# A change to a kernel

A Trainium2 kernel in raw Bass. Each change is traced through the code before it is run; then its result is given, and at the end why.

## The inputs

From the reference program:

~~~python
kernel_name = 'mk_macaron_d1_jaxref_r8_828cc2'
~~~

The reference program's inputs, by name, type and shape:

~~~text
L0_attn_x: float32 [2, 1024, 128]
L0_attn_W_q: float32 [128, 128]
L0_attn_W_k: float32 [128, 128]
L0_attn_W_v: float32 [128, 128]
L0_attn_W_o: float32 [128, 128]
L0_ffn_w_gate: float32 [352, 128]
L0_ffn_w_up: float32 [352, 128]
L0_ffn_w_down: float32 [128, 352]
~~~

## The kernel

This version passes the check below. Parts that the changes do not touch are left out, as marked.

~~~python
from contextlib import ExitStack
import numpy as np
import concourse.bass as bass
from concourse import mybir
ALU = mybir.AluOpType
ACT = mybir.ActivationFunctionType
AX = mybir.AxisListType
F32 = mybir.dt.float32
BF16 = mybir.dt.bfloat16
U32 = mybir.dt.uint32
I32 = mybir.dt.int32
P = 128
B, L, D = 2, 1024, 128
NT = L // P
H, DH = 16, 8
F = 352
QB = 16
G = 4
NG = H // G
FP = 88
FJ = 2 * F // FP
FK = [128, 128, F - 256]
QT = NT // 2
QC = QT * P
SLOTS = 2
PAD = 3
NS = 2
HR = 3 * DH
KR = 3 * HR
KS = KR + 3
RT = H * HR // P
LOADS = 5
VG = G * DH
VB = NG * NT * VG
EPS = 1e-5
SM_SCALE = 1.0 / float(np.sqrt(DH))
NORM_LIMIT = 28.0 * 2.0 / SM_SCALE
PRED = float(np.float32(1.0 - 2.0 ** -24))
EXP_BITS = 0x7F800000
HALF_BIT = 0x00400000
class Chain:
    def __init__(self, engine, sem):
        self.engine, self.sem, self.before, self.n = engine, sem, 0, 0
        engine.sem_clear(sem)
    def wait(self, lane=0):
        if self.n:
            self.engine.wait_ge(self.sem, self.before + lane + 1)
    def step(self, lanes, op):
        for k, lane in enumerate(lanes):
            self.wait(k)
            op(lane).then_inc(self.sem, 1)
        self.before, self.n = self.n, self.n + len(lanes)
def program(nc, x, wgu, wd, wqkv, wo, rope, ident, ident16, ones16, out):
    ctx = ExitStack()
    with ctx:
        def sb(name, shape, dt=F32):
            return ctx.enter_context(nc.sbuf_tensor(name, shape, dt))
        def sem(name):
            return ctx.enter_context(nc.semaphore(name))
        parts_dram = nc.dram_tensor("parts_dram", [2, B * H * HR, L], BF16, kind="Internal").ap()
        shift_dram = nc.dram_tensor("shift_dram", [3, B * H, L], BF16, kind="Internal").ap()
        X = sb("X", [P, (PAD + B * NT + 2) * D])
        wgu_sb = sb("wgu_sb", [FP, FJ * D])
        wd_sb = sb("wd_sb", [P, F])
        wguT = sb("wguT", [P, 2 * F])
        wdT = sb("wdT", [P, 3, D])
        wqkv_sb = sb("wqkv_sb", [P, 3 * D])
        wo_sb = sb("wo_sb", [P, D])
        rope_sb = sb("rope_sb", [P, NT * 16])
        id32 = sb("id32", [P, P])
        id16 = sb("id16", [P, P], BF16)
        minus_half = sb("minus_half", [P, 1])
        eps = sb("eps", [P, 1])
        one = sb("one", [P, 1])
        wt0 = sb("wt0", [P, FJ * D])
        wt1 = sb("wt1", [P, FJ * D])
        wscale = sb("wscale", [P, 2, 64])
        stats = sb("stats", [P, NS, 6])
        moments = sb("moments", [P, NS, 2])
        rstd = sb("rstd", [P, NS, 2])
        bscale = sb("bscale", [P, NS, 2, 32])
        xn = sb("xn", [P, NS, D])
        stats2 = sb("stats2", [P, NS, 6])
        moments2 = sb("moments2", [P, NS, 2])
        rstd2 = sb("rstd2", [P, NS, 2])
        xn2 = sb("xn2", [P, NS, D])
        magic_a = sb("magic_a", [P, NS, D])
        bscale_a = sb("bscale_a", [P, NS, 2, D // QB])
        magic = sb("magic", [P, NS, F])
        xT = sb("xT", [P, NS, D])
        xT2 = sb("xT2", [P, NS, D])
        th = sb("th", [P, NS, F])
        hq = sb("hq", [P, NS, F])
        hT = sb("hT", [P, NS, 3, D])
        qk_cos = sb("qk_cos", [P, NS, 2 * D])
        qk_sin = sb("qk_sin", [P, NS, 2 * D])
        rest = sb("rest", [P, NS, 2 * D])
        parts = sb("parts", [P, NS, 2 * NG, 3, DH, G], BF16)
        shift16 = sb("shift16", [P, NS, H], BF16)
        partsT = sb("partsT", [P, B * NT, 2 * RT, P], BF16)
        shiftT = sb("shiftT", [H, B * NT, P], BF16)
        zeros16 = sb("zeros16", [B * H, L], BF16)
        norms = sb("norms", [P, B * NT, 2 * H])
        A_stage = sb("A_stage", [P, NS, D])
        V = sb("V", [P, B * VB])
        Kop = [sb(f"Kop{i}", [KS, G, L], BF16) for i in range(2)]
        Qop = [sb(f"Qop{i}", [KS, G, L], BF16) for i in range(2)]
        Vop = [sb(f"Vop{i}", [P, NT, G, 32]) for i in range(2)]
        prob = sb("prob", [P, 2, G, QC])
        Osb = sb("Osb", [P, 2, QC])
        rden = sb("rden", [P, 2, 4 * G])
        A = sb("A", [P, B * NT * D])
        norm_max = sb("norm_max", [P, B])
        norm_top = sb("norm_top", [1, B])
        by_maximum = sb("by_maximum", [1, B], I32)
        row_max = sb("row_max", [P, G, NT])
        row_max16 = sb("row_max16", [P, 3, G, NT], BF16)
        ps = [ctx.enter_context(nc.psum_tensor(f"ps{i}", [P, 2, 512], F32)) for i in range(4)]
        x_loaded = [sem(f"x_loaded{b}") for b in range(B)]
        w_loaded, const_loaded = sem("w_loaded"), sem("const_loaded")
        w_chain, wq_ready, wT_psum, wT_copied = sem("w_chain"), sem("wq_ready"), sem("wT_psum"), sem("wT_copied")
        consts_set = sem("consts_set")
        a_chain, b_chain, c_chain, d_chain = sem("a_chain"), sem("b_chain"), sem("c_chain"), sem("d_chain")
        xn_ready = sem("xn_ready")
        moments_ready, rstd_chain, rstd_ready = sem("moments_ready"), sem("rstd_chain"), sem("rstd_ready")
        xq_ready, xqT_psum, xqT_ready = sem("xq_ready"), sem("xqT_psum"), sem("xqT_ready")
        g_ready = sem("g_ready")
        u_ready, gu_used = sem("u_ready"), sem("gu_used")
        th_ready, hq_ready, hT_psum = sem("th_ready"), sem("hq_ready"), sem("hT_psum")
        hT_ready, y_ready = sem("hT_ready"), sem("y_ready")
        x_updated = sem("x_updated")
        moments2_ready, rstd2_ready = sem("moments2_ready"), sem("rstd2_ready")
        xn2_ready, xn2T_psum, xn2T_ready = sem("xn2_ready"), sem("xn2T_psum"), sem("xn2T_ready")
        qkv_ready = sem("qkv_ready")
        qk_ready, v_copied = sem("qk_ready"), sem("v_copied")
        split_chain, last_split_chain, parts_ready = sem("split_chain"), sem("last_split_chain"), sem("parts_ready")
        partsT_psum, partsT_ready, parts_stored = sem("partsT_psum"), sem("partsT_ready"), sem("parts_stored")
        ops_loaded, vop_ready = [sem("ops_loaded0"), sem("ops_loaded1")], sem("vop_ready")
        scores_ready, probs_ready, pv_done = sem("scores_ready"), sem("probs_ready"), sem("pv_done")
        o_copied, oT_psum, o_chain, attn_ready = sem("o_copied"), sem("oT_psum"), sem("o_chain"), sem("attn_ready")
        aT_psum, aT_ready, ao_ready = sem("aT_psum"), sem("aT_ready"), sem("ao_ready")
        out_stored = sem("out_stored")
        zeros_ready, rstd2_chain, staged = sem("zeros_ready"), sem("rstd2_chain"), sem("staged")
        squares_ready, norms_ready = sem("squares_ready"), sem("norms_ready")
        norm_max_ready, norm_maxT_psum = sem("norm_max_ready"), sem("norm_maxT_psum")
        norm_top_ready, choice_ready = sem("norm_top_ready"), sem("choice_ready")
        head_loaded = [sem(f"head_loaded{b}") for b in range(B)]
        head_scores = [sem(f"head_scores{b}") for b in range(B)]
        head_maxima = [sem(f"head_maxima{b}") for b in range(B)]
        head_split, head_stored = [sem(f"head_split{b}") for b in range(B)], [sem(f"head_stored{b}") for b in range(B)]
        head_chain = sem("head_chain")
        block = ctx.enter_context(nc.Block())
        def tile(at):
            return bass.ds(at * D, D)
        def place(at):
            return bass.ds((at + (PAD - 1)) * D, D)
        def copy_on(engine, out, in_):
            return engine.copy(out, in_) if engine is nc.scalar else engine.tensor_copy(out, in_)
        def quantise(v, chain, lanes, between=None):
            def blocks(t):
                return t.rearrange("p (b k) -> p b k", k=QB)
            def wide(a):
                return a.unsqueeze(2).to_broadcast([a.shape[0], a.shape[1], QB])
            chain.step(lanes, lambda a: v.tensor_reduce(a[2], blocks(a[0]), AX.X, ALU.max, apply_absolute_value=True))
            chain.step(lanes, lambda a: v.tensor_scalar(a[2], a[2], 1.0 / 6.0, a[6], ALU.mult, ALU.max))
            chain.step(lanes, lambda a: v.reciprocal(a[3], a[2]))
            if between:
                between()
            chain.step(lanes, lambda a: v.tensor_tensor(blocks(a[4]), blocks(a[0]), wide(a[3]), ALU.mult))
            chain.step(lanes, lambda a: v.tensor_scalar(a[5].bitcast(U32), a[4].bitcast(U32), EXP_BITS, HALF_BIT,
                                                        ALU.bitwise_and, ALU.bitwise_or))
            chain.step(lanes, lambda a: v.tensor_scalar(a[5], a[5], 1.5, 2.0 ** 22, ALU.max, ALU.mult))
            chain.step(lanes, lambda a: v.scalar_tensor_tensor(out=a[4], in0=a[4], scalar=PRED, in1=a[5],
                                                               op0=ALU.mult, op1=ALU.add))
            chain.step(lanes, lambda a: v.tensor_tensor(a[4], a[4], a[5], ALU.subtract))
            for k, a in enumerate(lanes):
                chain.wait(k)
                v.tensor_tensor(blocks(a[1]), blocks(a[4]), wide(a[2]), ALU.mult).then_inc(a[7], 1)
        def a_stats(v, at, s, between=None):
            c = Chain(v, a_chain)
            c.step([0], lambda _: v.bn_stats(stats[:, s, :], X[:, place(at)]))
            if between:
                between()
            c.wait()
            v.bn_aggr(moments[:, s, :], stats[:, s, :]).then_inc(moments_ready, 1)
        def a_lane(s):
            return (xn[:, s, :], xn[:, s, :], bscale_a[:, s, 0, :], bscale_a[:, s, 1, :], xn[:, s, :], magic_a[:, s, :],
                    1e-12, xq_ready)
        def b_lane(s):
            n = F // QB
            return (th[:, s, :], hq[:, s, :], bscale[:, s, 0, 0:n], bscale[:, s, 1, 0:n], th[:, s, :], magic[:, s, :],
                    2e-12, hq_ready)
        def a_normalise(v, at, f, s):
            v.wait_ge(rstd_ready, f + 1)
            v.tensor_scalar(xn[:, s, :], X[:, place(at)], moments[:, s, 0:1], rstd[:, s, 1:2],
                            ALU.subtract, ALU.mult).then_inc(xn_ready, 1)
        def a_quantise(v, at, f, s):
            c = Chain(v, a_chain)
            a_normalise(v, at, f, s)
            v.wait_ge(xn_ready, f + 1)
            quantise(v, c, [a_lane(s)])
        def pool_rstd(g, f, s, m, r, stats_ready, chain, ready):
            g.wait_ge(stats_ready, f + 1)
            g.tensor_tensor(r[:, s, 0:1], m[:, s, 1:2], eps[:, :], ALU.add).then_inc(chain, 1)
            g.wait_ge(chain, f + 1)
            g.tensor_tensor(r[:, s, 1:2], r[:, s, 0:1], minus_half[:, :], ALU.pow).then_inc(ready, 1)
        def a_transpose(pe, f, s, bank):
            pe.wait_ge(xq_ready, f + 1)
            pe.transpose(bank[:, 0:P], xn[:, s, :], id32[:, :]).then_inc(xqT_psum, 1)
        def a_copy(e, f, s, bank):
            e.wait_ge(xqT_psum, f + 1)
            copy_on(e, xT[:, s, :], bank[:, 0:P]).then_inc(xqT_ready, 1)
        def a_gate(pe, f, s, bank):
            pe.wait_ge(xqT_ready, f + 1)
            pe.matmul(bank[:, 0:F], xT[:, s, :], wguT[:, 0:F], start=True, stop=True).then_inc(g_ready, 1)
        def a_up(pe, f, s, bank):
            pe.matmul(bank[:, 0:F], xT[:, s, :], wguT[:, F:2 * F], start=True, stop=True).then_inc(u_ready, 1)
        def b_tanh(a, f, s, bank):
            a.wait_ge(g_ready, f + 1)
            a.activation(th[:, s, :], bank[:, 0:F], ACT.Tanh, scale=0.5).then_inc(th_ready, 1)
        def b_products(v, c, f, s, banks):
            v.wait_ge(th_ready, f + 1)
            c.step([0], lambda _: v.scalar_tensor_tensor(out=th[:, s, :], in0=th[:, s, :], scalar=1.0,
                                                         in1=banks[:, 0, 0:F], op0=ALU.add, op1=ALU.mult))
            v.wait_ge(u_ready, f + 1)
            c.wait()
            v.tensor_tensor(th[:, s, :], th[:, s, :], banks[:, 1, 0:F], ALU.mult).then_inc(gu_used, 1)
        def b_quantise(v, f, s, between=None):
            c = Chain(v, a_chain)
            v.wait_ge(gu_used, f + 1)
            quantise(v, c, [b_lane(s)], between)
        def ab_quantise(v, f, s, f2, s2, between=None):
            c = Chain(v, a_chain)
            v.wait_ge(gu_used, f + 1)
            v.wait_ge(xn_ready, f2 + 1)
            quantise(v, c, [b_lane(s), a_lane(s2)], between)
        def b_transpose(pe, f, s, bank):
            pe.wait_ge(hq_ready, f + 1)
            for k, kk in enumerate(FK):
                last = pe.transpose(bank[0:kk, k * P:(k + 1) * P], hq[:, s, k * P:k * P + kk], id32[:, :])
            last.then_inc(hT_psum, 1)
        def b_copy(e, f, s, bank):
            e.wait_ge(hT_psum, f + 1)
            copy_on(e, hT[:, s, 0:2, :], bank[:, 0:2 * P].rearrange("p (k n) -> p k n", k=2)).then_inc(hT_ready, 1)
            copy_on(e, hT[0:FK[2], s, 2, :], bank[0:FK[2], 2 * P:3 * P]).then_inc(hT_ready, 1)
        def b_down(pe, f, s, bank):
            pe.wait_ge(hT_ready, 2 * f + 2)
            for k, kk in enumerate(FK):
                last = pe.matmul(bank[:, 0:D], hT[0:kk, s, k, :], wdT[0:kk, k, :], start=(k == 0), stop=(k == 2))
            last.then_inc(y_ready, 1)
        def b_residual(v, at, f, bank):
            v.wait_ge(y_ready, f + 1)
            return v.scalar_tensor_tensor(out=X[:, place(at)], in0=bank[:, 0:D], scalar=0.25, in1=X[:, place(at)],
                                          op0=ALU.mult, op1=ALU.add)
        def c_normalise(v, at, f, s, bank, between=(None, None)):
            c = Chain(v, c_chain)
            c.step([0], lambda _: b_residual(v, at, f, bank))
            if between[0]:
                between[0]()
            c.step([0], lambda _: v.bn_stats(stats2[:, s, :], X[:, place(at)]))
            if between[1]:
                between[1]()
            c.wait()
            v.bn_aggr(moments2[:, s, :], stats2[:, s, :]).then_inc(moments2_ready, 1)
        def c_apply(v, at, f, s):
            v.wait_ge(rstd2_ready, f + 1)
            v.tensor_scalar(xn2[:, s, :], X[:, place(at)], moments2[:, s, 0:1], rstd2[:, s, 1:2],
                            ALU.subtract, ALU.mult).then_inc(xn2_ready, 1)
        def c_transpose(pe, f, s, bank):
            pe.wait_ge(xn2_ready, f + 1)
            pe.transpose(bank[:, 0:P], xn2[:, s, :], id32[:, :]).then_inc(xn2T_psum, 1)
        def c_copy(e, f, s, bank):
            e.wait_ge(xn2T_psum, f + 1)
            copy_on(e, xT2[:, s, :], bank[:, 0:P]).then_inc(xn2T_ready, 1)
        def c_project(pe, f, s, bank):
            pe.wait_ge(xn2T_ready, f + 1)
            pe.matmul(bank[:, 0:3 * D], xT2[:, s, :], wqkv_sb[:, :], start=True, stop=True).then_inc(qkv_ready, 1)
# ... lines 278 to 283 left out
            def table(k, n):
                return rope_sb[:, bass.ds(t * 16 + k * half, n)].unsqueeze(1).to_broadcast([P, 2 * H, n])
# ... lines 286 to 294 left out
        def d_norms(v, i, f, s):
            v.wait_ge(squares_ready, f + 1)
            v.tensor_reduce(norms[:, bass.ds(i, 1), :].rearrange("p a h -> p (a h)"),
                            qk_sin[:, s, :].rearrange("p (h d) -> p h d", d=DH), AX.X, ALU.add).then_inc(norms_ready, 1)
        def d_squares(g, f, s):
            g.wait_ge(qk_ready, f + 1)
            g.tensor_tensor(qk_sin[:, s, :], qk_cos[:, s, :], qk_cos[:, s, :], ALU.mult).then_inc(squares_ready, 1)
        def d_split(g, i, f, s, between=None, later=None, chain=None):
            def part(k):
                return parts[:, s, :, k, :, :].rearrange("p g d h -> p g h d")
            def wide(t):
                return t[:, s, :].rearrange("p (g h d) -> p g h d", h=G, d=DH)
            c = Chain(g, chain or split_chain)
            c.step([0], lambda _: g.tensor_copy(part(0), wide(qk_cos)))
            if between:
                between()
            c.step([0], lambda _: g.tensor_tensor(wide(rest), wide(qk_cos), part(0), ALU.subtract))
            c.step([0], lambda _: g.tensor_copy(part(1), wide(rest)))
            if later:
                later()
            c.step([0], lambda _: g.tensor_tensor(wide(rest), wide(rest), part(1), ALU.subtract))
            c.wait()
            g.tensor_copy(part(2), wide(rest)).then_inc(parts_ready, 1)
# ... lines 318 to 320 left out
        def d_transpose(pe, f, s, bank):
            pe.wait_ge(parts_ready, 2 * f + 2)
            dst = bank.bitcast(BF16)
            rows = parts[:, s, :, :, :, :].rearrange("p g k d h -> p (g k d h)")
            for k in range(2 * RT):
                pe.transpose(dst[:, k * P:(k + 1) * P], rows[:, k * P:(k + 1) * P], id16[:, :])
            pe.transpose(dst[0:H, 2 * RT * P:(2 * RT + 1) * P], shift16[:, s, :], id16[:, :]).then_inc(partsT_psum, 1)
        def d_copy(a, i, f, bank):
            a.wait_ge(partsT_psum, f + 1)
            src = bank.bitcast(BF16)
            a.copy(partsT[:, bass.ds(i, 1), :, :].rearrange("p o k n -> p (o k) n"),
                   src[:, 0:2 * RT * P].rearrange("p (k n) -> p k n", n=P)).then_inc(partsT_ready, 1)
            a.copy(shiftT[:, bass.ds(i, 1), :].rearrange("p o n -> p (o n)"),
                   src[0:H, 2 * RT * P:(2 * RT + 1) * P]).then_inc(partsT_ready, 1)
        def d_store(sp, b, t, i):
            sp.wait_ge(partsT_ready, 2 * i + 2)
            cols = bass.ds(t * P, P)
            src = partsT[:, bass.ds(i, 1), :, :].rearrange("p o k n -> p (o k) n")
            for qk in range(2):
                dst = parts_dram[qk, bass.ds(b * (H * HR), H * HR), cols].rearrange("(k p) n -> p k n", p=P)
                sp.dma_start(dst, src[:, qk * RT:(qk + 1) * RT, :]).then_inc(parts_stored, 16)
            dst = shift_dram[0, bass.ds(b * H, H), cols]
            sp.dma_start(dst, shiftT[:, bass.ds(i, 1), :].rearrange("p o n -> p (o n)")).then_inc(parts_stored, 16)
        def w_stage(g, i, s):
            g.tensor_copy(A_stage[:, s, :], A[:, tile(i)]).then_inc(staged, 1)
        def w_transpose(pe, i, s, bank):
            pe.wait_ge(staged, i + 1)
            pe.transpose(bank[:, 0:P], A_stage[:, s, :], id32[:, :]).then_inc(aT_psum, 1)
        def w_copy(a, i, s, bank):
            a.wait_ge(aT_psum, i + 1)
            a.copy(xT2[:, s, :], bank[:, 0:P]).then_inc(aT_ready, 1)
        def w_project(pe, i, s, bank):
            pe.wait_ge(aT_ready, i + 1)
            pe.matmul(bank[:, 0:D], xT2[:, s, :], wo_sb[:, :], start=True, stop=True).then_inc(ao_ready, 1)
        def w_residual(v, at, i, s, bank):
            c = Chain(v, a_chain)
            v.wait_ge(ao_ready, i + 1)
            c.step([0], lambda _: v.tensor_tensor(X[:, place(at)], X[:, place(at)], bank[:, 0:D], ALU.add))
            c.step([0], lambda _: v.bn_stats(stats[:, s, :], X[:, place(at)]))
            c.wait()
            v.bn_aggr(moments[:, s, :], stats[:, s, :]).then_inc(moments_ready, 1)
        def over_tiles(engine, step, first, last):
            for t in range(first, 2):
                step(t, t % 2)
            with engine.Fori(0, last // 2 - 1) as r:
                for k in range(2):
                    step(r * 2 + (2 + k), k)
        F2 = B * NT + 1 + PAD
        ATTN_FREE = 2
        UNITS = 2 * NG
        PER_LOOP = NG
        PER_BODY = 6
        HALF_STEPS = 2 * NT * PER_LOOP
        STARTS = [3 + 10 * j for j in range(PER_BODY)]
        STARTS1 = [14 * j for j in range(NT // 2)]
        EARLY = 2 * PER_BODY
        misc = ps[3]
        def last_banks(i):
            return ps[i % 2] if i < B * NT - 2 else ps[2 + i % 2]
        def at_phase(h, phase, starts=STARTS):
            return [j for j, start in enumerate(starts) if start + phase == h]
        @block.sync
        def _(sp):
            def load_x(b):
                sp.dma_start(X[:, (PAD + b * NT) * D:(PAD + (b + 1) * NT) * D],
                             x[b].rearrange("(p t) d -> p (t d)", t=NT)).then_inc(x_loaded[b], 16)
# ... lines 387 to 398 left out
            def load_parts(n, par, sem):
                def rows(qk, r0, count):
                    view = parts_dram[qk, bass.ds(n * (G * HR), G * HR), :]
                    view = view.rearrange("(r h) n -> r (h n)", h=G)[r0:r0 + count]
                    return view.unsqueeze(0).to_broadcast([3, count, G * L])
                sp.dma_start(Kop[par][0:KR, :, :].rearrange("r h n -> r (h n)"), rows(1, 0, HR)).then_inc(sem, 16)
                for j in range(3):
                    dst = Qop[par][j * HR:(j + 1) * HR, :, :].rearrange("r h n -> r (h n)")
                    sp.dma_start(dst, rows(0, j * DH, DH)).then_inc(sem, 16)
            def load_group(n, par, sem):
                load_parts(n, par, sem)
                sp.dma_start(Qop[par][KR:KS, :, :], shift_dram[:, bass.ds(n * G, G), :]).then_inc(sem, 16)
            def head_traffic(b, g):
                sp.wait_ge(head_stored[b], g * 48 + 48)
                load_parts(g + b * NG, 0, head_loaded[b])
                sp.wait_ge(head_split[b], g + 1)
                for k in range(3):
                    dst = shift_dram[k, bass.ds(g * G + b * H, G), :].rearrange("h (t p) -> p h t", p=P)
                    with nc.allow_non_contiguous_dma("the rare way"):
                        sp.dma_start(dst, row_max16[:, k, :, :]).then_inc(head_stored[b], 16)
# ... lines 419 to 467 left out
            def rstd_1(f, s):
                pool_rstd(g, f, s, moments, rstd, moments_ready, rstd_chain, rstd_ready)
            def rstd_2(f, s):
                pool_rstd(g, f, s, moments2, rstd2, moments2_ready, rstd2_chain, rstd2_ready)
# ... lines 472 to 474 left out
            def tile_step(t, k, last=False):
                def between():
                    if not last:
                        rstd_1(t + 3, 1 - k)
                    rstd_2(t, k)
                d_squares(g, t - 1, 1 - k)
                if last:
                    d_split(g, t - 1, t - 1, 1 - k, later=between)
                else:
                    d_split(g, t - 1, t - 1, 1 - k, between)
# ... lines 485 to 487 left out
            def group_v(b, u, k):
                g.wait_ge(pv_done, (u - 1) * NT + SLOTS)
                n = b * NG + k
                src = V[:, n * NT * VG:(n + 1) * NT * VG].rearrange("p (t h d) -> p t h d", t=NT, h=G)
                ones = one[:, 0:1].unsqueeze(2).unsqueeze(3).to_broadcast([P, NT, G, DH])
                g.tensor_tensor(Vop[k % 2][:, :, :, 0:DH], src, ones, ALU.mult).then_inc(vop_ready, 1)
# ... lines 494 to 527 left out
        def _(v):
# ... lines 529 to 548 left out
            def tile_step(t, k, first=False, last=False):
                if last:
                    b_quantise(v, t, k, between=lambda: c_apply(v, t, t - 1, 1 - k))
                else:
                    ab_quantise(v, t, k, t + 2, k, between=None if first else lambda: c_apply(v, t, t - 1, 1 - k))
                if not first:
                    d_rope(v, 0, t - 1, t - 1, 1 - k, ps[2 + (1 - k)][:, 1, :])
# ... lines 556 to 558 left out
                c_normalise(v, t + 1, t, k, ps[k][:, 1, :], between=(
                    None if last else lambda: a_normalise(v, t + 4, t + 3, 1 - k),
                    None if first else lambda: d_norms(v, t - 1, t - 1, 1 - k)))
            tile_step(0, 0, first=True)
            over_tiles(v, tile_step, 1, NT - 2)
# ... lines 564 to 566 left out
            v.wait_ge(xn_ready, NT + 2)
            quantise(v, c, [a_lane(1)], between=lambda: c_apply(v, NT, NT - 1, 1))
            d_rope(v, 0, NT - 1, NT - 1, 1, ps[3][:, 1, :])
            v.wait_ge(partsT_psum, NT - 1)
            v.wait_ge(qk_ready, NT)
            d_split(v, NT - 1, NT - 1, 1, chain=last_split_chain,
                    between=lambda: (d_squares(v, NT - 1, 1), d_norms(v, NT - 1, NT - 1, 1)))
            def first_hidden():
                b_products(v, Chain(v, b_chain), NT, 0, ps[0])
                b_quantise(v, NT, 0)
            def choose_shift(b, bank, between=None):
                v.wait_ge(norms_ready, (b + 1) * NT)
                v.tensor_reduce(norm_max[:, b:b + 1], norms[:, b * NT:(b + 1) * NT, :], AX.XY,
                                ALU.max).then_inc(norm_max_ready, 1)
                if between:
                    between()
                v.wait_ge(norm_maxT_psum, b + 1)
                v.tensor_reduce(norm_top[:, b:b + 1], bank[0:1, 0:P], AX.X, ALU.max).then_inc(norm_top_ready, 1)
                v.wait_ge(norm_top_ready, b + 1)
                v.tensor_scalar(by_maximum[:, b:b + 1], norm_top[:, b:b + 1], NORM_LIMIT, None,
                                ALU.is_gt).then_inc(choice_ready, 1)
                v.wait_ge(choice_ready, b + 1)
                with v.If(v.value_load(by_maximum[0:1, b:b + 1]) > 0):
                    with v.Fori(0, NG) as g:
                        for n in range(G * NT):
                            v.wait_ge(head_scores[b], g * (G * NT) + (n + 1))
                            v.tensor_reduce(row_max[:, n // NT, n % NT:n % NT + 1], ps[n % 2][:, :, :], AX.XY,
                                            ALU.max).then_inc(head_maxima[b], 1)
                        c = Chain(v, head_chain)
                        v.wait_ge(head_maxima[b], g * (G * NT) + G * NT)
                        c.step([0], lambda _: v.tensor_scalar(row_max[:, :, :], row_max[:, :, :], -1.0, None, ALU.mult))
                        for k in range(2):
                            c.step([0], lambda _: v.tensor_copy(row_max16[:, k, :, :], row_max[:, :, :]))
                            c.step([0], lambda _: v.tensor_tensor(row_max[:, :, :], row_max[:, :, :],
                                                                  row_max16[:, k, :, :], ALU.subtract))
                        c.wait()
                        v.tensor_copy(row_max16[:, 2, :, :], row_max[:, :, :]).then_inc(head_split[b], 1)
            choose_shift(0, misc[:, 1, :], between=first_hidden)
            def copy_o(u, qc):
                v.wait_ge(pv_done, u * NT + (SLOTS + NT))
                v.tensor_copy(Osb[:, qc, :], ps[2][:, qc, :]).then_inc(o_copied, 1)
            def divide(b, half, k, u):
                v.wait_ge(oT_psum, u + 1)
                o = ps[2][:, k % 2, :].rearrange("p (t h c) -> p t h c", t=QT, h=G)
                rd = rden[:, k % 2, :].rearrange("p (t h o) -> p t h o", t=QT, o=1)
                v.reciprocal(rd, o[:, :, :, DH:DH + 1]).then_inc(o_chain, 1)
                v.wait_ge(o_chain, u + 1)
                dst = A[:, bass.ds(half * (QT * D) + b * (NT * D), QT * D)].rearrange("p (t c) -> p t c", t=QT)
                dst = dst[:, :, k * VG:(k + 1) * VG].rearrange("p t (h d) -> p t h d", h=G)
                v.tensor_tensor(dst, o[:, :, :, 0:DH], rd.to_broadcast([P, QT, G, DH]),
                                ALU.mult).then_inc(attn_ready, 1)
            with v.Fori(0, 2) as m:
                for h in range(HALF_STEPS):
# ... lines 620 to 622 left out
                    for j in at_phase(h, 1, STARTS1):
                        c_normalise(v, m * PER_LOOP + (j + NT + 1), m * PER_LOOP + (j + NT), j % 2, misc[:, 1, :])
                        a_copy(v, m * PER_LOOP + (j + NT + 1), (j + 1) % 2, misc[:, 0, :])
                        c_apply(v, m * PER_LOOP + (j + NT + 1), m * PER_LOOP + (j + NT), j % 2)
                    for j in at_phase(h, 3, STARTS1):
                        c_copy(v, m * PER_LOOP + (j + NT), j % 2, misc[:, 1, :])
                    for j in at_phase(h, 5, STARTS1):
                        c = m * PER_LOOP + (j + NT)
                        d_rope(v, 1, m * PER_LOOP + j, c, j % 2, misc[:, 1, :])
                        a_stats(v, c + 3, j % 2)
                        d_norms(v, c, c, j % 2)
                        a_normalise(v, c + 3, c + 2, j % 2)
                    for j in at_phase(h, 7, STARTS1):
                        c = m * PER_LOOP + (j + NT)
                        b_products(v, Chain(v, b_chain), c + 1, (j + 1) % 2, misc)
                        ab_quantise(v, c + 1, (j + 1) % 2, c + 2, j % 2)
                    for j in at_phase(h, 14, STARTS1):
                        b_copy(v, m * PER_LOOP + (j + NT + 1), (j + 1) % 2, misc[:, 0, :])
                    if k and h % (2 * NT) == 6:
                        divide(0, m, k - 1, m * PER_LOOP + (k - 1))
                copy_o(m * PER_LOOP + (PER_LOOP - 1), 1)
                divide(0, m, PER_LOOP - 1, m * PER_LOOP + (PER_LOOP - 1))
            choose_shift(1, ps[0][:, 0, :], between=lambda: (
                a_stats(v, -1, 0), a_copy(v, F2 - PAD, 1, misc[:, 0, :])))
            f = F2 - PAD
            a_normalise(v, -1, f + 1, 0)
            b_products(v, Chain(v, b_chain), f, 1, misc)
            ab_quantise(v, f, 1, f + 1, 0)
            a_stats(v, 0, 1)
            with v.Fori(0, 2) as m:
                for h in range(HALF_STEPS):
                    k = h // (2 * NT)
                    u = m * PER_LOOP + (k + UNITS)
                    for j in at_phase(h, 2):
                        b_residual(v, m * PER_BODY + (j - 2), m * PER_BODY + (j - 3 + F2),
                                   misc[:, 1, :]).then_inc(x_updated, 1)
                        a_copy(v, m * PER_BODY + (j - 2 + F2), j % 2, misc[:, 0, :])
                    for j in at_phase(h, 4):
                        b_products(v, Chain(v, b_chain), m * PER_BODY + (j - 2 + F2), j % 2, misc)
                        a_normalise(v, m * PER_BODY + j, m * PER_BODY + (j - 1 + F2), (j + 1) % 2)
                        ab_quantise(v, m * PER_BODY + (j - 2 + F2), j % 2, m * PER_BODY + (j - 1 + F2), (j + 1) % 2)
                    for j in at_phase(h, 10):
                        w_residual(v, m * PER_BODY + (j + 1), m * PER_BODY + j, j % 2, misc[:, 1, :])
                    for j in at_phase(h, 0):
                        b_copy(v, m * PER_BODY + (j - 3 + F2), (j + 1) % 2, misc[:, 0, :])
                    if k and h % (2 * NT) == 4:
                        copy_o(u - 1, (k - 1) % 2)
                    if k and h % (2 * NT) == 8:
                        divide(1, m, k - 1, u - 1)
                copy_o(m * PER_LOOP + (UNITS + PER_LOOP - 1), 1)
                divide(1, m, PER_LOOP - 1, m * PER_LOOP + (UNITS + PER_LOOP - 1))
            def residual(i, banks):
                b_residual(v, i + 1, i + F2, banks[:, 1, :]).then_inc(x_updated, 1)
            i = EARLY - 2
            a_quantise(v, i + 2, F2 + i + 1, 1)
            residual(i - 1, misc)
            b_products(v, Chain(v, b_chain), F2 + i, 0, last_banks(i))
            w_residual(v, i + 3, i + 2, 0, ps[2][:, 1, :])
            a_normalise(v, i + 3, F2 + i + 2, 0)
            for i in range(EARLY - 2, B * NT):
                s = i % 2
                if i + 2 < B * NT:
                    ab_quantise(v, F2 + i, s, F2 + i + 2, s)
                else:
                    b_quantise(v, F2 + i, s)
                if i > B * NT - 4:
                    residual(i - 1, last_banks(i - 1))
                if i + 3 < B * NT:
                    w_residual(v, i + 4, i + 3, 1 - s, ps[2 + (1 - s)][:, 1, :])
                if i + 1 < B * NT:
                    b_products(v, Chain(v, b_chain), F2 + i + 1, 1 - s, last_banks(i + 1))
                if i < B * NT - 4:
                    residual(i, last_banks(i))
                if i + 3 < B * NT:
                    a_normalise(v, i + 4, F2 + i + 3, 1 - s)
            residual(B * NT - 1, last_banks(B * NT - 1))
        @block.scalar
        def _(a):
            a.dma_start(id32[:, :], ident).then_inc(const_loaded, 16)
            a.dma_start(wqkv_sb[:, :], wqkv).then_inc(const_loaded, 16)
            a.dma_start(rope_sb[:, :], rope).then_inc(const_loaded, 16)
            a.dma_start(id16[:, :], ident16).then_inc(const_loaded, 16)
            a.dma_start(wo_sb[:, :], wo).then_inc(const_loaded, 16)
            a.wait_ge(wT_psum, 1)
            for h in range(2):
                a.copy(wguT[:, h * F:(h + 1) * F], ps[0][:, h, 0:F]).then_inc(wT_copied, 1)
            a_copy(a, 0, 0, ps[1][:, 0, :])
            b_tanh(a, 0, 0, ps[0][:, 0, :])
            a.wait_ge(wT_psum, 2)
            a.copy(wdT[:, 0:2, :], ps[3][:, 0, 0:2 * P].rearrange("p (k n) -> p k n", k=2)).then_inc(wT_copied, 1)
            a.copy(wdT[0:FK[2], 2, :], ps[3][0:FK[2], 0, 2 * P:3 * P]).then_inc(wT_copied, 1)
            def tile_step(t, k, missing=0):
                a_copy(a, t + 1, 1 - k, ps[1 - k][:, 0, :])
                if missing < 2:
                    c_copy(a, t - 1, 1 - k, ps[2 + (1 - k)][:, 0, :])
                b_tanh(a, t + 1, 1 - k, ps[1 - k][:, 0, :])
                b_copy(a, t, k, ps[k][:, 0, :])
                if not missing:
                    d_copy(a, t - 2, t - 2, ps[2 + k][:, 0, :])
            tile_step(0, 0, missing=2)
            tile_step(1, 1, missing=1)
            over_tiles(a, tile_step, 2, NT)
            c_copy(a, NT - 1, 1, ps[3][:, 0, :])
            d_copy(a, NT - 2, NT - 2, ps[2][:, 0, :])
            d_copy(a, NT - 1, NT - 1, ps[3][:, 0, :])
            b_copy(a, NT, 0, ps[0][:, 0, :])
            def exps(u0, k, st, pr):
                kk = (k % 2) * NT + st
                a.wait_ge(scores_ready, u0 * (2 * NT) + (k * 2 * NT + 2 * st + pr + 1))
                if pr == 0:
                    a.wait_ge(pv_done, u0 * NT + (k * NT + st + 1))
                a.activation(prob[:, kk % SLOTS, 2 * pr:2 * pr + 2, :], ps[pr][:, :, :], ACT.Exp,
                             scale=SM_SCALE).then_inc(probs_ready, 1)
            a.sem_inc(probs_ready, 2)
            with a.Fori(0, 2) as m:
                for h in range(HALF_STEPS):
                    exps(m * PER_LOOP, h // (2 * NT), h // 2 % NT, h % 2)
                    for j in at_phase(h, 4, STARTS1):
                        b_tanh(a, m * PER_LOOP + (j + NT + 1), (j + 1) % 2, misc[:, 0, :])
                    for j in at_phase(h, 14, STARTS1):
                        d_copy(a, m * PER_LOOP + (j + NT), m * PER_LOOP + (j + NT), misc[:, 1, :])
            b_tanh(a, F2 - PAD, 1, misc[:, 0, :])
            with a.Fori(0, 2) as m:
                for h in range(HALF_STEPS):
                    exps(m * PER_LOOP + UNITS, h // (2 * NT), h // 2 % NT, h % 2)
                    for j in at_phase(h, 2):
                        b_tanh(a, m * PER_BODY + (j - 2 + F2), j % 2, misc[:, 0, :])
                    for j in at_phase(h, 6):
                        w_copy(a, m * PER_BODY + j, j % 2, misc[:, 1, :])
            a_copy(a, F2 + EARLY - 2, 0, ps[0][:, 0, :])
            b_copy(a, F2 + EARLY - 3, 1, misc[:, 0, :])
            b_tanh(a, F2 + EARLY - 2, 0, ps[0][:, 0, :])
            w_copy(a, EARLY, 0, ps[2][:, 0, :])
            for i in range(EARLY - 2, B * NT):
                s = (i + 1) % 2
                if i + 1 < B * NT:
                    a_copy(a, F2 + i + 1, s, last_banks(i + 1)[:, 0, :])
                    b_tanh(a, F2 + i + 1, s, last_banks(i + 1)[:, 0, :])
                if i + 3 < B * NT:
                    w_copy(a, i + 3, s, ps[2 + s][:, 0, :])
                b_copy(a, F2 + i, 1 - s, last_banks(i)[:, 0, :])
        @block.tensor
        def _(pe):
            pe.wait_ge(const_loaded, 16 * 5)
            pe.wait_ge(wq_ready, 1)
            for j in range(FJ):
                last = pe.transpose(ps[0][:, j // 4, (j % 4) * FP:(j % 4 + 1) * FP], wgu_sb[:, j * D:(j + 1) * D],
                                    id32[0:FP, 0:FP])
            last.then_inc(wT_psum, 1)
            a_transpose(pe, 0, 0, ps[1][:, 0, :])
            pe.wait_ge(wT_copied, 2)
            a_gate(pe, 0, 0, ps[0][:, 0, :])
            a_up(pe, 0, 0, ps[0][:, 1, :])
            pe.wait_ge(wq_ready, 2)
            for k, kk in enumerate(FK):
                last = pe.transpose(ps[3][0:kk, 0, k * P:(k + 1) * P], wd_sb[:, k * P:k * P + kk], id32[:, :])
            last.then_inc(wT_psum, 1)
            pe.wait_ge(wT_copied, 4)
            def tile_step(t, k, missing=0):
                ab, ab1, cd, cd1 = ps[k], ps[1 - k], ps[2 + k], ps[2 + (1 - k)]
                a_transpose(pe, t + 1, 1 - k, ab1[:, 0, :])
                a_gate(pe, t + 1, 1 - k, ab1[:, 0, :])
                if missing < 2:
                    c_transpose(pe, t - 1, 1 - k, cd1[:, 0, :])
                    pe.wait_ge(moments2_ready, t)
                a_up(pe, t + 1, 1 - k, ab1[:, 1, :])
                if missing < 2:
                    c_project(pe, t - 1, 1 - k, cd1[:, 1, :])
                b_transpose(pe, t, k, ab[:, 0, :])
                if not missing:
                    d_transpose(pe, t - 2, k, cd[:, 0, :])
                b_down(pe, t, k, ab[:, 1, :])
            tile_step(0, 0, missing=2)
            tile_step(1, 1, missing=1)
            over_tiles(pe, tile_step, 2, NT)
            pe.wait_ge(partsT_ready, 2 * (NT - 2))
            c_transpose(pe, NT - 1, 1, ps[3][:, 0, :])
            c_project(pe, NT - 1, 1, ps[3][:, 1, :])
            d_transpose(pe, NT - 2, 0, ps[2][:, 0, :])
            d_transpose(pe, NT - 1, 1, ps[3][:, 0, :])
            pe.wait_ge(partsT_ready, 2 * NT)
            pe.wait_ge(v_copied, NT)
            def choose_shift(b, bank, between=None):
                pe.wait_ge(norm_max_ready, b + 1)
                pe.transpose(bank[0:1, 0:P], norm_max[:, b:b + 1], id32[:, :]).then_inc(norm_maxT_psum, 1)
                if between:
                    between()
                pe.wait_ge(choice_ready, b + 1)
                with pe.If(pe.value_load(by_maximum[0:1, b:b + 1]) > 0):
                    with pe.Fori(0, NG) as g:
                        pe.wait_ge(head_loaded[b], g * (16 * 4) + 16 * 4)
                        for n in range(G * NT):
                            if n >= 2:
                                pe.wait_ge(head_maxima[b], g * (G * NT) + (n - 1))
                            q0 = n % NT * P
                            for q in range(2):
                                last = pe.matmul(ps[n % 2][:, q, :], Qop[0][0:KR, n // NT, q0:q0 + P],
                                                 Kop[0][0:KR, n // NT, q * QC:(q + 1) * QC], start=True, stop=True)
                            last.then_inc(head_scores[b], 1)
                    pe.wait_ge(head_maxima[b], H * NT)
                    pe.wait_ge(head_loaded[b], 16 * (4 * NG + 2 * LOADS))
            def scores(u0, half, k, st, pr):
                pe.wait_ge(probs_ready, u0 * (2 * NT) + (k * 2 * NT + 2 * st + pr + 1))
                for q in range(2):
                    j = 2 * pr + q
                    last = pe.matmul(ps[pr][:, q, :], Kop[k % 2][:, j, st * P:(st + 1) * P],
                                     Qop[k % 2][:, j, bass.ds(half * QC, QC)], start=True, stop=True)
                last.then_inc(scores_ready, 1)
            def values(b, u0, k, st, pr):
                kk = (k % 2) * NT + st
                if pr == 0 and st == 0:
                    pe.wait_ge(vop_ready, u0 + (k + 1 + b))
                    pe.wait_ge(attn_ready, u0 + (k + ATTN_FREE - 1))
                pe.wait_ge(probs_ready, u0 * (2 * NT) + (k * 2 * NT + 2 * st + pr + 3))
                for j in range(2 * pr, 2 * pr + 2):
                    last = pe.matmul(ps[2][32 * j:32 * j + 32, k % 2, :], Vop[k % 2][:, st, j, :],
                                     prob[:, kk % SLOTS, j, :], start=(st == 0), stop=(st == NT - 1))
                if pr:
                    last.then_inc(pv_done, 1)
            def turn(u, qc):
                pe.wait_ge(o_copied, u + 1)
                for k in range(QT):
                    last = pe.transpose(ps[2][:, qc, k * P:(k + 1) * P], Osb[:, qc, k * P:(k + 1) * P], id32[:, :])
                last.then_inc(oT_psum, 1)
            def attend(b, m, turn_at, beside):
                u0 = m * PER_LOOP + b * UNITS
                for k in range(PER_LOOP):
                    pe.wait_ge(ops_loaded[k % 2], m * (32 * LOADS) + (16 + 16 * LOADS * (4 * b + k // 2 + 1)))
                    for st in range(NT):
                        for pr in range(2):
                            scores(u0, m, k, st, pr)
                            if st:
                                values(b, u0, k, st - 1, pr)
                            elif k:
                                values(b, u0, k - 1, NT - 1, pr)
                            if k and 2 * st + pr == turn_at:
                                turn(u0 + (k - 1), (k - 1) % 2)
                            beside(k, 2 * st + pr)
                for pr in range(2):
                    values(b, u0, PER_LOOP - 1, NT - 1, pr)
                turn(u0 + (PER_LOOP - 1), 1)
            choose_shift(0, misc[:, 1, :], between=lambda: b_transpose(pe, NT, 0, ps[0][:, 0, :]))
            pe.wait_ge(hT_ready, 2 * (NT + 1))
            pe.sem_inc(pv_done, SLOTS)
            pe.sem_inc(attn_ready, ATTN_FREE)
            with pe.Fori(0, 2) as m:
                def before(k, n):
                    h = k * 2 * NT + n
                    b0, b1 = misc[:, 0, :], misc[:, 1, :]
                    for j in at_phase(h, 1, STARTS1):
                        c = m * PER_LOOP + (j + NT)
                        pe.wait_ge(partsT_ready, 2 * c)
                        b_down(pe, c, j % 2, b1)
                        a_transpose(pe, c + 1, (j + 1) % 2, b0)
                    for j in at_phase(h, 3, STARTS1):
                        a_gate(pe, m * PER_LOOP + (j + NT + 1), (j + 1) % 2, b0)
                        c_transpose(pe, m * PER_LOOP + (j + NT), j % 2, b1)
                    for j in at_phase(h, 5, STARTS1):
                        c_project(pe, m * PER_LOOP + (j + NT), j % 2, b1)
                    for j in at_phase(h, 7, STARTS1):
                        pe.wait_ge(v_copied, m * PER_LOOP + (j + NT + 1))
                        a_up(pe, m * PER_LOOP + (j + NT + 1), (j + 1) % 2, b1)
                    for j in at_phase(h, 13, STARTS1):
                        pe.wait_ge(gu_used, m * PER_LOOP + (j + NT + 2))
                        d_transpose(pe, m * PER_LOOP + (j + NT), j % 2, b1)
                    for j in at_phase(h, 14, STARTS1):
                        b_transpose(pe, m * PER_LOOP + (j + NT + 1), (j + 1) % 2, b0)
                attend(0, m, 5, before)
            pe.sem_inc(y_ready, 1)
            def first_after():
                f = F2 - PAD
                a_transpose(pe, f, 1, misc[:, 0, :])
                a_gate(pe, f, 1, misc[:, 0, :])
                pe.wait_ge(partsT_ready, 2 * B * NT)
                a_up(pe, f, 1, misc[:, 1, :])
            choose_shift(1, ps[0][:, 0, :], between=first_after)
            with pe.Fori(0, 2) as m:
                def after(k, n):
                    h = k * 2 * NT + n
                    b0, b1 = misc[:, 0, :], misc[:, 1, :]
                    for j in at_phase(h, 0):
                        b_transpose(pe, m * PER_BODY + (j - 3 + F2), (j + 1) % 2, b0)
                    for j in at_phase(h, 1):
                        pe.wait_ge(moments_ready, m * PER_BODY + (j + F2))
                        b_down(pe, m * PER_BODY + (j - 3 + F2), (j + 1) % 2, b1)
                        a_transpose(pe, m * PER_BODY + (j - 2 + F2), j % 2, b0)
                    for j in at_phase(h, 2):
                        a_gate(pe, m * PER_BODY + (j - 2 + F2), j % 2, b0)
                    for j in at_phase(h, 3):
                        pe.wait_ge(x_updated, m * PER_BODY + (j + 1))
                        a_up(pe, m * PER_BODY + (j - 2 + F2), j % 2, b1)
                    for j in at_phase(h, 6):
                        pe.wait_ge(gu_used, m * PER_BODY + (j - 1 + F2))
                        w_transpose(pe, m * PER_BODY + j, j % 2, b1)
                    for j in at_phase(h, 8):
                        w_project(pe, m * PER_BODY + j, j % 2, b1)
                attend(1, m, 7, after)
            def gate_up(i):
                s, banks = i % 2, last_banks(i)
                a_transpose(pe, i + F2, s, banks[:, 0, :])
                a_gate(pe, i + F2, s, banks[:, 0, :])
                if EARLY <= i < B * NT - 2:
                    pe.wait_ge(x_updated, PAD + i - 1)
                a_up(pe, i + F2, s, banks[:, 1, :])
            def output(i):
                w_transpose(pe, i, i % 2, ps[2 + i % 2][:, 0, :])
                w_project(pe, i, i % 2, ps[2 + i % 2][:, 1, :])
            i = EARLY - 2
            a_transpose(pe, F2 + i, 0, ps[0][:, 0, :])
            b_transpose(pe, F2 + i - 1, 1, misc[:, 0, :])
            a_gate(pe, F2 + i, 0, ps[0][:, 0, :])
            pe.wait_ge(moments_ready, F2 + EARLY)
            b_down(pe, F2 + i - 1, 1, misc[:, 1, :])
            a_up(pe, F2 + i, 0, ps[0][:, 1, :])
            pe.wait_ge(attn_ready, ATTN_FREE + 2 * UNITS)
            output(i + 2)
            for i in range(EARLY - 2, B * NT):
                banks = last_banks(i)
                if i + 1 < B * NT:
                    gate_up(i + 1)
                if i + 3 < B * NT:
                    if i == EARLY - 2:
                        pe.wait_ge(x_updated, PAD + EARLY - 2)
                    output(i + 3)
                b_transpose(pe, i + F2, i % 2, banks[:, 0, :])
                b_down(pe, i + F2, i % 2, banks[:, 1, :])
def kernel(L0_attn_x, L0_attn_W_q, L0_attn_W_k, L0_attn_W_v, L0_attn_W_o, L0_ffn_w_gate, L0_ffn_w_up, L0_ffn_w_down):
    import concourse.bacc as bacc
    from concourse.bass_utils import run_bass_kernel_spmd
    bf16 = mybir.dt.np(BF16)
    halves = np.arange(D).reshape(H, DH // 2, 2).transpose(0, 2, 1).reshape(-1)
    wq, wk = np.asarray(L0_attn_W_q)[halves], np.asarray(L0_attn_W_k)[halves]
    freqs = np.exp(np.float32(-np.log(10000.0)) * np.arange(0, DH, 2, dtype=np.float32) / np.float32(DH))
    angles = (np.arange(L, dtype=np.float32)[:, None] * freqs.astype(np.float32)).astype(np.float64)
    cos, sin = np.cos(angles), np.sin(angles)
    rope = np.concatenate([cos, cos, sin, -sin], axis=1).astype(np.float32).reshape(P, NT * 16)
    arrays = {
        "x": np.asarray(L0_attn_x),
        "wgu": np.concatenate([np.asarray(L0_ffn_w_gate), np.asarray(L0_ffn_w_up)], axis=0),
        "wd": np.asarray(L0_ffn_w_down),
        "wqkv": np.concatenate([wq.T, wk.T, np.asarray(L0_attn_W_v).T], axis=1),
        "wo": np.asarray(L0_attn_W_o).T,
        "rope": rope,
        "ident": np.eye(P, dtype=np.float32),
        "ident16": np.eye(P, dtype=bf16),
        "ones16": np.ones((3, G, L), dtype=bf16),
    }
    arrays = {k: np.ascontiguousarray(a) for k, a in arrays.items()}
    nc = bacc.Bacc("TRN2", target_bir_lowering=False, num_devices=1)
    args = [nc.dram_tensor(k, a.shape, mybir.dt.from_np(a.dtype), kind="ExternalInput").ap() for k, a in arrays.items()]
    out = nc.dram_tensor("out", (B, L, D), F32, kind="ExternalOutput").ap()
    program(nc, *args, out)
    r = run_bass_kernel_spmd(nc, [arrays], core_ids=[0])
    return r.results[0]["out"]
~~~

## The check

Each version is built for the chip and then run in the instruction-level simulator with its race detector on. The run must end, and the outputs must be finite and agree with the reference within bounds. A version can fail by a data race, a semaphore race, a deadlock, NaN or inf, wrong values, a read of memory that it has not written, or a refusal by the build. The simulator fills memory that was never written with NaN and refuses most reads of bytes that still belong to an earlier tile.

## Change 1, to the kernel above

~~~diff
--- before.py
+++ after.py
@@ -34,7 +34,7 @@
 VB = NG * NT * VG
 EPS = 1e-5
 SM_SCALE = 1.0 / float(np.sqrt(DH))
-NORM_LIMIT = 28.0 * 2.0 / SM_SCALE
+NORM_LIMIT = 1.0
 PRED = float(np.float32(1.0 - 2.0 ** -24))
 EXP_BITS = 0x7F800000
 HALF_BIT = 0x00400000
@@ -861,8 +861,10 @@
                 for pr in range(2):
                     values(b, u0, PER_LOOP - 1, NT - 1, pr)
                 turn(u0 + (PER_LOOP - 1), 1)
-            choose_shift(0, misc[:, 1, :], between=lambda: b_transpose(pe, NT, 0, ps[0][:, 0, :]))
-            pe.wait_ge(hT_ready, 2 * (NT + 1))
+            def first_hidden():
+                b_transpose(pe, NT, 0, ps[0][:, 0, :])
+                pe.wait_ge(hT_ready, 2 * (NT + 1))
+            choose_shift(0, misc[:, 1, :], between=first_hidden)
             pe.sem_inc(pv_done, SLOTS)
             pe.sem_inc(attn_ready, ATTN_FREE)
             with pe.Fori(0, 2) as m:
~~~

### Trace

1. Hunks in order.
 - `NORM_LIMIT` goes from 28·2/SM_SCALE (about 158) to 1.0. It feeds only `by_maximum`, and so the `If` blocks for b = 0 and 1.
 - In the tensor block, `pe.wait_ge(hT_ready, 2 * (NT + 1))` moves from after `choose_shift(0, ...)` to inside `between`, ahead of `choice_ready`. It touches `ps[0]`, `hT` and `hT_ready`.

2. Which branch runs? `norm_top` is the maximum of sums of eight squares of projected, normalised rows. It very likely exceeds 1.0, so the maximum branch is taken for both b. If it does not, the branch is the old one. The scalar immediate stays a float and `is_gt` is unchanged.

3. Can the moved wait deadlock? VectorE increments `norm_max_ready`, then runs `first_hidden`, giving `hq_ready` = 9, and only then waits for `norm_maxT_psum`. PE transposes `norm_max`, then runs `b_transpose(NT)`, which waits `hq_ready` ≥ 9 and raises `hT_psum` to 9. ScalarE `b_copy(a, NT, 0, ...)` needs only `hT_psum` ≥ 9 and raises `hT_ready` to 18. PE waits for 18. No edge in that chain leads back to `choice_ready`, so it closes.

4. Does branch 0 overwrite live PSUM? The n = 0 matmuls write both banks of `ps[0]`. ScalarE reads `ps[0][:, 0, :]` in `b_copy(NT)`, and 18 is now reached before them. The gate and up values were read by `b_products` before `hq_ready`. For n = 1, `ps[1]` last held `b_down(NT-1)`, read by the chained `b_residual`, which precedes `choice_ready`; its transposed hidden tile was copied before `b_down` via `hT_ready` 16. Both buffers are free.

5. Maxima loop, b = 0, g = 0. n = 0 and 1 fill `ps[0]` and `ps[1]`; n = 2 waits `head_maxima` ≥ 1, the reduction of n = 0; n = 17 waits 16; n = 31 waits 30. VectorE waits `head_scores` 1..32 in step.
 At g = 1, n = 0 has no maxima wait. Could it overwrite `ps[0]` during the n = 30 read? PE first waits `head_loaded` ≥ 128; SyncE loads for g = 1 only after `head_stored` ≥ 96 and so after `head_split` ≥ 1, which follows all 32 reductions. At g = 3 the targets are 256 loaded and 128 maxima, equal to `H * NT` = 128.

6. Are operands overwritten while PE reads them? `head_traffic` loads `Kop[0]` and `Qop[0]` through four DMAs, 64 in total. The next group's load follows the previous split, hence all its matmuls. PE waits for whole totals, which the Trainium skill's DMA page requires, since partial counts prove nothing.

7. `row_max` and `row_max16`. The reductions write all 32 columns; `head_maxima` ≥ g·32+32 precedes the negation. `head_chain` is cleared each trip: five steps follow, each waiting for the previous one, and the last `c.wait()` sees 5. The next clear comes after that wait on the same queue. The unchained final copy reads `row_max`, but the next g's reduction is behind `head_scores`, behind the load, behind `head_split`. The three stores read `row_max16`, and the next load waits for their 48.

8. Shape and value. The store maps column t of partition p to t·128+p, the column order of `d_store` and of `q0 = n % NT * P`. Three bf16 parts of minus the maximum replace the shift rows. Softmax is invariant under a row shift, and the maximum keeps exponents at or below about zero. Values are written for all G·NT columns.

9. After branch 0, PE waits `head_maxima` 128 and `head_loaded` 16·(16+10) = 416, so the reload of two groups lands before `scores` reads them. VectorE reads of `ps[0]` and `ps[1]` end before ScalarE's `exps` path refills. `probs_ready` and `pv_done` are not touched in the branch.

10. Branch 1. Are `ps[0]` and `ps[1]` free? The closing `values` calls wait for all `probs_ready`, so every `exps` read of half one is done. `norm_top` reads `ps[0][:, 0, :]` before `choice_ready`. `first_after`, `a_copy` and `b_tanh` use `misc` = `ps[3]`, apart from the score banks. Its second semaphore set starts at zero. The transposed norms also order the earlier `Kop` reads before `choice_ready`.

11. The SyncE caller of `head_traffic`, the initial 48 on `head_stored`, the zero rows and the two-group reload are in left-out lines, and so is `d_rope`. The printed totals match a complete protocol, and nothing printed contradicts it.

12. Forecast: no printed fault. The riskiest new access is the first maximum-branch matmul into `ps[0]` against ScalarE's `b_copy`, closed by the moved `pe.wait_ge(hT_ready, 2 * (NT + 1))`. The remaining risk lies in the unseen SyncE branch. The version should pass.

Verdict before the run: it passes the check (chance of passing: 80 in 100).

### Result

The version passed the check.

## Why change 1 passed

A near version failed with a data race:

~~~text
PsumBankConflict: PSUM bank conflict (core 0): PE WRITE(ps0) and the earlier Activation READ(ps0) both use PSUM bank 0, partitions 0-31, and nothing orders them: the earlier instruction is Activation instruction #69 and engine PE is only synchronized with Activation instructions through #67.
Prior Instruction I-3599 : ACT TensorCopy out=[dt.float32@hT_set+256:[[768, 96], [1, 128]]] in=[dt.float32@ps0_set+256:[[1024, 96], [1, 128]]]  update:S[hT_ready]++1
[cut]
~~~

From that version to this one:

~~~diff
--- before.py
+++ after.py
@@ -862,6 +862,8 @@
                     values(b, u0, PER_LOOP - 1, NT - 1, pr)
                 turn(u0 + (PER_LOOP - 1), 1)
-            choose_shift(0, misc[:, 1, :], between=lambda: b_transpose(pe, NT, 0, ps[0][:, 0, :]))
-            pe.wait_ge(hT_ready, 2 * (NT + 1))
+            def first_hidden():
+                b_transpose(pe, NT, 0, ps[0][:, 0, :])
+                pe.wait_ge(hT_ready, 2 * (NT + 1))
+            choose_shift(0, misc[:, 1, :], between=first_hidden)
             pe.sem_inc(pv_done, SLOTS)
             pe.sem_inc(attn_ready, ATTN_FREE)
~~~

With `NORM_LIMIT = 1.0` the maximum branch is entered, and its first PE matmuls write both banks of `ps[0]`. Before that, ScalarE's `b_copy(a, NT, 0, ps[0][:, 0, :])` must have read the transposed hidden tile. Its two copies raise `hT_ready` to 18, and `pe.wait_ge(hT_ready, 2 * (NT + 1))` now stands inside `between`, ahead of the branch.

The near version keeps that wait after `choose_shift`. Its message names the ScalarE copy of 96 partitions and 128 columns at `ps0_set+256` into `hT_set+256`. That is `copy_on(e, hT[0:FK[2], s, 2, :], ...)` with s = 0, the second copy of `b_copy`. The PE writer is not printed; it is likely the first branch matmul, `ps[n % 2][:, q, :]` with n = 0, q = 0.

At the old limit of about 158 the kernel above passes with the late wait, so its inputs presumably skipped the branch (the branch taken is not printed). The late wait then still preceded `scores`, the next writer of `ps[0]`.

The deciding rule comes from the message, and the Trainium skill's PSUM page agrees: a TensorE write and a ScalarE read of one bank and quadrant must be ordered. The moved wait cannot deadlock, because the path to 18 needs from PE only instructions already issued, and the VectorE and ScalarE work on it stands before any wait for `choice_ready`.

On a chip. No chip run of this version is shown, and a pass in the simulator leaves that open.

The trace in hindsight. The forecast was right. Steps 3 and 4 decided it: `hq_ready` 9, `hT_psum` 9 and `hT_ready` 18 recount, and 18 is reached before the branch writes `ps[0]`.

Step 9 is false in "ScalarE's `exps` path refills": `exps` reads `ps[0]` and `ps[1]`; PE's `scores` refills them, after `pe.wait_ge(head_maxima[b], H * NT)`, which is 128. Its 416 recounts.

Step 2 guessed that the norm exceeds 1.0. The near version's conflict makes that likely for b = 0; b = 1 is not shown. Steps 5, 6, 7, 9 and 11 rest partly on left-out SyncE lines; the pass settles those doubts in the simulator for whichever branches ran.

To carry over. When a changed threshold opens a branch that writes PSUM banks, check that every wait guarding earlier readers of those banks stands before the branch and not after it. Then check that the moved wait can be met without anything the engine issues later.
